# A change to a kernel

A Trainium2 kernel in Tile for eight cores. Each change is traced through the code before it is run; then its result is given, and at the end why.

## The inputs

From the reference program:

~~~python
kernel_name = 'mk_conv_attn_hybrid_d2_conv_nchw256_52d0c3'
~~~

The reference program's inputs, by name, type and shape, before any split over the cores:

~~~text
x: bfloat16 [1, 256, 48, 48]
L0_conv_Wq: bfloat16 [256, 256]
L0_conv_bq: bfloat16 [256]
L0_conv_Wk: bfloat16 [256, 256]
L0_conv_bk: bfloat16 [256]
L0_conv_Wv: bfloat16 [256, 256]
L0_conv_bv: bfloat16 [256]
L0_conv_Wo: bfloat16 [256, 256]
L0_conv_bo: bfloat16 [256]
L1_attn_W0: bfloat16 [256, 256]
L1_attn_b0: bfloat16 [256]
L1_attn_Ws: bfloat16 [256, 64]
L1_attn_bs: bfloat16 [64]
L1_attn_Wqkv: bfloat16 [256, 768]
L1_attn_bqkv: bfloat16 [768]
L1_attn_Wout: bfloat16 [256, 256]
L1_attn_bout: bfloat16 [256]
L1_ffn_Wg: bfloat16 [256, 8]
L1_ffn_bg: bfloat16 [8]
L1_ffn_W1: bfloat16 [8, 256, 1024]
L1_ffn_b1: bfloat16 [8, 1024]
L1_ffn_W2: bfloat16 [8, 1024, 256]
L1_ffn_b2: bfloat16 [8, 256]
~~~

## The kernel

This version passes the check below. Parts that the changes do not touch are left out, as marked.

~~~python
# ... lines 1 to 3 stand in the diff
from concourse.masks import make_identity
ACT = mybir.ActivationFunctionType
ALU = mybir.AluOpType
AX = mybir.AxisListType
F32 = mybir.dt.float32
BF = mybir.dt.bfloat16
I32 = mybir.dt.int32
U32 = mybir.dt.uint32
PSUM = bass.MemoryType.PSUM
GROUPS = [list(range(8))]
NPX = 2304
CAP = 128
LIMIT = 2.0 * (8.0 * 60.0) ** 2 / 1.05
T = 288
NQ = 1152
TT = 96
QT = 9
NSLOT = 81
SH = 256
XCH = ((0, 448, 288), (448, 704, 448), (1152, 704, 448), (1856, 448, 288))
def input_shard_spec():
    return {}
def kernel(tc, ins, outs):
    nc = tc.nc
    X = ins["x"].rearrange("a c h w -> (a c) (h w)")
# ... lines 29 to 32 left out
    with tc.tile_pool(name="const", bufs=1) as cp, tc.tile_pool(name="work", bufs=1) as wk, tc.tile_pool(name="psT", bufs=1, space=PSUM) as pt:
        def pj(shape, dt=F32):
            return pt.tile(shape, dt, name="pj", tag="pj")
        dum = wk.tile([1, 2], F32, name="dum")
        nc.vector.memset(dum[:], 0.0)
        nc.scalar.activation(dum[:, 1:2], dum[:, 0:1], ACT.Exp)
        rows_e = cp.tile([6, 128], BF, name="rows_e")
        nc.scalar.dma_start(out=rows_e[0:2, :], in_=w["L0_conv_bk"].rearrange("(a n) -> a n", n=128))
        nc.scalar.dma_start(out=rows_e[2:6, :].rearrange("p (d n) -> p d n", d=2), in_=w["L0_conv_bq"].rearrange("(a b n) -> a b n", b=1, n=64).broadcast_to([4, 2, 64]))
        bvb = cp.tile([128, 256], BF, name="bvb")
        nc.scalar.dma_start(out=bvb[:], in_=vec("L0_conv_bv").broadcast_to([128, 256]))
        nhalf = cp.tile([128, 3, 1], F32, name="nhalf")
        nc.vector.memset(nhalf[:], -0.5)
        xs = cp.tile([128, 2, NPX], BF, name="xs")
        for off, n, a in XCH:
            nc.sync.dma_start(out=xs[:, :, off:off + n], in_=X[:, off:off + n].rearrange("(k p) n -> p k n", p=128))
        wz = cp.tile([128, 512], BF, name="wz")
        nc.vector.memset(wz[:], 0.0)
        idb = cp.tile([128, 128], BF, name="idb")
        make_identity(nc, idb[:])
        gm = cp.tile([128, 16, 8], F32, name="gm")
        nc.gpsimd.memset(gm[:], 0.125)
        nc.gpsimd.affine_select(out=gm[:], in_=gm[:], compare_op=ALU.is_ge, fill=0.0, base=0, pattern=[[-8, 16], [0, 8]], channel_multiplier=1)
        nc.gpsimd.affine_select(out=gm[:], in_=gm[:], compare_op=ALU.is_ge, fill=0.0, base=7, pattern=[[8, 16], [0, 8]], channel_multiplier=-1)
# ... lines 57 to 59 left out
            return t
        wk_n = load2("L0_conv_Wk", 256, nc.gpsimd)
        wq_n = load2("L0_conv_Wq", 256, nc.gpsimd)
        wv_n = load2("L0_conv_Wv", 256, nc.gpsimd)
        n_act = sum(c[2] for c in XCH)
# ... lines 65 to 75 stand in the diff
        nc.gpsimd.memset(one_r[:], 1.0)
        kvo = cp.tile([128, 2, 516], BF, name="kvo")
        kva = cp.tile([128, 18, 516], BF, name="kva")
        kvs, kvg = kva[:, 0:2], [kva[:, 2:10], kva[:, 10:18]]
        def vview(t, i):
            return t[:, i, 256:516].rearrange("p (h d) -> p h d", h=4)
        for t in (kvo, kvs):
            for i in range(2):
                nc.gpsimd.memset(vview(t, i)[:, :, 64:65], 1.0)
        wo_n = load2("L0_conv_Wo", 256, nc.sync)
# ... lines 86 to 102 left out
        nc.sync.dma_start(out=bgb[:], in_=vec("L1_ffn_bg").broadcast_to([TT, 8]))
        b2n = cp.tile([8, 256], BF, name="b2n")
        nc.sync.dma_start(out=b2n[:], in_=w["L1_ffn_b2"])
        w1 = cp.tile([128, 8, 2, 1024], BF, name="w1")
        w2 = cp.tile([128, 8, 8, 256], BF, name="w2")
        junk = wk.tile([128, 512], BF, name="junk")
        stc = wk.tile([128, 4], F32, name="stc")
        aacc = [wk.tile([128, 2], F32, name="aacc%d" % c) for c in range(len(XCH) - 1)] + [stc[:, 2:4]]
        nblk = sum((n + 511) // 512 for _, n, _ in XCH)
# ... lines 112 to 133 stand in the diff
        w0T = cp.tile([128, 2, 256], BF, name="w0T")
        cole = cp.tile([128, 6], F32, name="cole")
        cols = cp.tile([128, 64], F32, name="cols")
        b0c = cp.tile([128, 2], BF, name="b0c")
        wsr = cp.tile([128, 2, 64], BF, name="wsr")
# ... lines 139 to 145 left out
        mask4 = cp.tile([128, 4, 64], BF, name="mask4")
        osb = wk.tile([128, QT, 64], BF, name="osb")
        sel0 = cp.tile([8, 128], BF, name="sel0")
        iot = cp.tile([TT, 3, 8], F32, name="iot")
        cap = cp.tile([TT, CAP], BF, name="cap")
# ... lines 151 to 156 stand in the diff
            def warm(n, ps, rhs):
                for _ in range(n):
                    nc.tensor.matmul(ps[:, 0, 0:rhs.shape[-1]], wz[:, 0:128], rhs, start=True, stop=True)
            def transpose_w(dst, src, eng, ps):
                for co in range(2):
# ... lines 162 to 192 stand in the diff
            def evac_k(dst, ps, co, eng):
                out, in_ = dst[:, :, co * 128:(co + 1) * 128], ps.rearrange("p (a n) -> p a n", a=2)
                if eng is nc.scalar:
# ... lines 196 to 239 stand in the diff
                for c in range(4):
                    u, j = divmod(4 * n + c, QT)
                    if runs and runs[-1][1] == u:
                        runs[-1][3] += 1
                    else:
                        runs.append([c, u, j, 1])
                for c, u, j, m in runs:
                    i, co = divmod(u, 2)
                    for r in range(2):
# ... lines 249 to 254 stand in the diff
                    for c in range(4):
                        u, j = divmod(4 * n + c, QT)
                        i, co = divmod(u, 2)
                        v0 = 256 + (2 * co + r) * 65
                        if j >= 7:
                            held.append((p, r, c, u, j, i, v0))
                            continue
                        for g in range(2):
                            h = slice(g * 64, g * 64 + 64)
                            nc.tensor.matmul(o[:, g, j * 65:j * 65 + 65], p[h, r, c * 128:(c + 1) * 128], key_tile(i)[h, v0:v0 + 65], start=(u == 0 and r == 0 and j == 0), stop=(u == 35 and r == 1), skip_group_check=True)
                if len(held) >= 8 or n == NSLOT - 1:
                    for p, r, c, u, j, i, v0 in held:
                        nc.tensor.matmul(o[:, 2, (j - 7) * 65:(j - 6) * 65], p[:, r, c * 128:(c + 1) * 128], key_tile(i)[:, v0:v0 + 65], start=(u == 0 and r == 0 and j == 7), stop=(u == 35 and r == 1), skip_group_check=True)
                    held.clear()
            work = {}
# ... lines 270 to 276 stand in the diff
                        nc.tensor.transpose(ps[:, m, co * 128:(co + 1) * 128], wop[:, co, m * 128:(m + 1) * 128], idb[:])
                nc.vector.tensor_copy(woT[:], ps[:])
            ksq = xs[:].rearrange("p k n -> p (k n)").rearrange("p (i n) -> p i n", n=256)
            qsq = wk.tile([128, NQ], BF, name="qsq")
            halves = cp.tile([128, 2], BF, name="halves")
# ... lines 282 to 284 left out
            def squares():
# ... lines 286 to 288 left out
                nc.gpsimd.tensor_tensor(qsq[:], qdf, qdf, ALU.mult)
                nc.gpsimd.tensor_tensor(ksq[:, 0:2], kvs[:, :, 0:256], kvs[:, :, 0:256], ALU.mult)
                for a in range(2):
                    nc.gpsimd.tensor_tensor(ksq[:, 2 + 8 * a:10 + 8 * a], kvg[a][:, :, 0:256], kvg[a][:, :, 0:256], ALU.mult)
            def norms(part):
                if part == 0:
                    nps.append(pj([128, 128]))
                    for t in range(QT):
                        nc.tensor.matmul(nps[0][:, 72 + t:73 + t], qsq[:, t * 128:(t + 1) * 128], ones[:, 0:1], start=True, stop=True)
                for i in range(6 * part, 6 * part + 6):
                    for co in range(2):
                        nc.tensor.matmul(nps[0][:, 4 * i + 2 * co:4 * i + 2 * co + 2], ksq[:, i, co * 128:(co + 1) * 128], halves[:], start=True, stop=True)
                if part == 2:
                    nc.vector.tensor_reduce(nrm[:, 0:1], nps[0][:, 0:72], AX.X, ALU.max)
                    nc.vector.tensor_reduce(nrm[:, 1:2], nps[0][:, 72:81], AX.X, ALU.max)
            def bound():
                ps = pj([1, 2, 128])
# ... lines 306 to 308 left out
                nc.vector.tensor_reduce(m2[:], ps[:], AX.X, ALU.max)
                pr = wk.tile([1, 1], F32, name="pr")
                nc.vector.tensor_tensor(pr[:], m2[:, 0, :], m2[:, 1, :], ALU.mult)
                nc.vector.tensor_single_scalar(flag[:], pr[:], LIMIT, ALU.is_le)
            def fold_s():
                ps = pj([128, 2, 64])
# ... lines 315 to 318 left out
            def center(dst, src, n):
                ps = pj([128, 1, n])
                for k in range(2):
                    nc.tensor.matmul(ps[:, 0, :], ones[:], src[:, k, :], start=k == 0, stop=k == 1)
                nc.vector.scalar_tensor_tensor(dst[:], ps[:].broadcast_to([128, 2, n]), -1.0 / 256, src[:], ALU.mult, ALU.add)
            def fold_bs():
                ps = pj([1, 64])
                for k in range(2):
                    nc.tensor.matmul(ps[:], b0c[:, k:k + 1], ws_n[:, k, :], start=k == 0, stop=k == 1)
                nc.vector.tensor_tensor(bws[:], ps[:], bs_r[:], ALU.add)
                ps = pj([TT, 64])
                nc.tensor.matmul(ps[:], ones[0:1, 0:TT], bws[:], start=True, stop=True)
                nc.vector.tensor_copy(bwsb[:], ps[:])
            def fold_qkv(c, m):
                ps = pj([128, 384])
# ... lines 334 to 336 left out
            def fold_bq(m):
                ps = pj([1, 384])
                for k in range(2):
                    nc.tensor.matmul(ps[:], b0c[:, k:k + 1], wqkv_n[:, k, m * 384:(m + 1) * 384], start=k == 0, stop=k == 1)
                nc.vector.tensor_tensor(bq2r[:, m * 384:(m + 1) * 384], ps[:], bqkv_r[:, m * 384:(m + 1) * 384], ALU.add)
            def late_cols():
                ps = pj([128, 66], BF)
                nc.tensor.transpose(ps[:], rows[:], idb[:66, :66])
                nc.vector.tensor_copy(cols[:], ps[:, 0:64])
                nc.vector.tensor_copy(b0c[:], ps[:, 64:66])
            def late_const():
# ... lines 348 to 362 left out
                nc.gpsimd.iota(cap_i[:], pattern=[[1, CAP]], base=1, channel_multiplier=0)
                nc.gpsimd.tensor_copy(cap[:], cap_i[:])
                nc.gpsimd.memset(ut[:], 1.0)
                nc.gpsimd.affine_select(out=ut[:], in_=ut[:], compare_op=ALU.is_gt, fill=0.0, base=0, pattern=[[1, TT]], channel_multiplier=-1)
                for i in range(3):
# ... lines 368 to 396 stand in the diff
                            h = slice(r * 64, r * 64 + 64)
                            nc.tensor.matmul(s[:, r, 0:256], qdf[h, j * 128:(j + 1) * 128], kc[h, 0, 0:256], start=True, stop=True)
                        nc.vector.tensor_reduce(mt[:, j, :], s[:, :, 0:256], AX.XY, ALU.max)
                    nc.vector.tensor_tensor(mx[:], mx[:], mt[:], ALU.max)
                nm = wk.tile([128, 2, 64], BF, name="nm")
                nc.vector.memset(nm[:], 0.0)
                for r in range(2):
                    nc.vector.tensor_scalar_mul(nm[:, r, 0:QT], mx[:, :, 0], -1.0)
                ps = pj([128, 128], BF)
                nc.tensor.transpose(ps[:], nm[:].rearrange("p a b -> p (a b)"), idb[:])
                nmt = wk.tile([128, 1, 128], BF, name="nmt")
                nc.vector.tensor_copy(nmt[:, 0, :], ps[:])
                pick = wk.tile([128, QT, 128], BF, name="pick")
                nc.gpsimd.memset(pick[:], 0.0)
                for r in range(2):
                    nc.gpsimd.affine_select(out=pick[:], in_=pick[:], compare_op=ALU.not_equal, fill=1.0, base=-64 * r, pattern=[[-1, QT], [0, 128]], channel_multiplier=1)
# ... lines 413 to 460 stand in the diff
                return slice(i * TT, (i + 1) * TT)
            def add_t(i, lhsT, rhs, stop=False):
                nc.tensor.matmul(ti(i), lhsT, rhs, start=False, stop=stop, skip_group_check=True)
            def add_c(c, lhsT, rhs, start=False):
                nc.tensor.matmul(accs[c][:, 0:T], lhsT, rhs, start=start, stop=False, skip_group_check=True)
            def stats(st, mv, r):
                def eps_pow(i):
                    nc.gpsimd.tensor_scalar_add(r[:, i, :], mv[:, i, 1:2], 1e-5)
                    nc.gpsimd.tensor_tensor(r[:, i, :], r[:, i, :], nhalf[0:TT, i, :], ALU.pow)
                nc.vector.bn_stats(st[:, 0, :], ti(0))
                nc.vector.bn_stats(st[:, 1, :], ti(1))
                nc.vector.bn_aggr(mv[:, 0, :], st[:, 0, :])
                eps_pow(0)
                nc.vector.bn_stats(st[:, 2, :], ti(2))
                nc.vector.bn_aggr(mv[:, 1, :], st[:, 1, :])
                eps_pow(1)
                nc.vector.bn_aggr(mv[:, 2, :], st[:, 2, :])
                eps_pow(2)
            def turn(dst, src, eng, i, pool):
                ps = pool([128, 2, TT], BF)
                for k in range(2):
# ... lines 482 to 490 stand in the diff
                    add_t(i, ones[0:1, 0:TT], bo_r[:])
# ... lines 492 to 497 stand in the diff
                    for t in range(3):
                        for a in range(2):
                            nc.tensor.matmul(ps[a * 64:(a + 1) * 64, t].rearrange("p m n -> p (m n)"), osb[:, 3 * i + t, :], idb[:, a * 64:(a + 1) * 64], start=True, stop=True)
                    (vcopy, scopy, vcopy)[i](oT[:, :, 3 * i:3 * i + 3, :].rearrange("p m t n -> p t m n"), ps[:])
                warm2(2)
# ... lines 503 to 513 left out
                tT = wk.tile([128, 2, T], BF, name="tT")
# ... lines 515 to 521 left out
                for c in range(2):
                    scopy(tT[:, c, :], accs[c][:, 0:T])
                warm2(6)
                ps = ph([TT, 3, 64])
# ... lines 526 to 528 left out
                for i in range(3):
                    nc.scalar.activation(x1[:, i, :], ti(i), ACT.Identity, bias=mv1[:, i, 0:1], scale=-1.0)
                for i in range(3):
                    nc.vector.scalar_tensor_tensor(sl[:, i, :], ps[:, i, :], r1[:, i, :], bwsb[:], ALU.mult, ALU.add)
                    nc.vector.tensor_reduce(mx[:, i, :], sl[:, i, :], AX.X, ALU.max, negate=True)
                    nc.scalar.activation(se[:, i, :], sl[:, i, :], ACT.Exp, bias=mx[:, i, :], accum_out=sm[:, i, :])
# ... lines 535 to 538 left out
                warm2(8)
                zp = pm([128, 3, 64])
                for i in range(3):
                    nc.vector.reciprocal(sm[:, i, :], sm[:, i, :])
                    nc.vector.scalar_tensor_tensor(smr[:, i, :], sm[:, i, :], -1.0, r1[:, i, :], ALU.mult, ALU.mult)
                    nc.vector.tensor_scalar(sw[:, i, :], se[:, i, :], sm[:, i, :], None, ALU.mult)
                    nc.vector.tensor_scalar(swr[:, i, :], se[:, i, :], smr[:, i, :], None, ALU.mult)
                    for c in (2, 0, 1):
                        lhsT = ones[0:TT, :] if c == 2 else x1[:, i, c * 128:(c + 1) * 128]
                        nc.tensor.matmul(zp[:, c, :], lhsT, (sw if c == 2 else swr)[:, i, :], start=i == 0 and c == 2, stop=i == 2 and c == 1, skip_group_check=True)
# ... lines 549 to 551 left out
                with tc.collective(replica_groups=GROUPS, shared_outs=[zall[:]], sems=1) as cc:
                    (recv,) = cc.sems
                    inc = cc.remote_dma_broadcast_einops(zall[:], zs[:], remote_sem=recv, repeat="R p f -> S p R f")
                    cc.wait_inc(recv, inc, acquire=[zall[:]])
                swT = wk.tile([64, T], BF, name="swT")
                ps = pm([64, T], BF)
                for i in range(3):
                    nc.tensor.transpose(ps[:, tok(i)], sw[:, i, :], idb[:TT, :TT])
                scopy(swT[:], ps[:])
                warm2(14)
                dsum, zsum = pm([128, 64]), pm([128, 2, 64])
                for r in range(8):
                    nc.tensor.matmul(dsum[:], idb[:], zall[:, r, 128:192], start=r == 0, stop=r == 7)
                for r in range(8):
                    nc.tensor.matmul(zsum[:].rearrange("p a b -> p (a b)"), idb[:], zall[:, r, 0:128], start=r == 0, stop=r == 7)
# ... lines 567 to 607 left out
                nc.vector.tensor_tensor(sd[:], sc[:], smx[:].broadcast_to([128, 4, 64]), ALU.subtract)
                scopy(vw[:, 0], vwp[0][:])
                nc.scalar.activation(sd[:], sd[:], ACT.Exp, scale=32.0 ** -0.5)
# ... lines 611 to 613 left out
                nc.vector.tensor_reduce(sz[:], sd[:], AX.X, ALU.add)
                nc.vector.reciprocal(sz[:], sz[:])
                sa = wk.tile([128, 4, 64], BF, name="sa")
                nc.vector.tensor_tensor(sa[:], sd[:], sz[:].broadcast_to([128, 4, 64]), ALU.mult)
                warm2(10)
                aT = wk.tile([128, 2, 128], BF, name="aT")
                ps = pm([128, 2, 128], BF)
                for g in range(2):
                    nc.tensor.transpose(ps[:, g, :], sa[:, 2 * g:2 * g + 2, :].rearrange("p a b -> p (a b)"), idb[:])
                vcopy(aT[:], ps[:])
                mp = pm([64, 256])
# ... lines 625 to 637 left out
                for c in range(2):
                    scopy(tT[:, c, :], accs[c][:, 0:T])
                warm2(7)
                lg = ph([TT, 3, 8])
# ... lines 642 to 644 left out
                warm2(8)
                x2 = wk.tile([TT, 3, 256], BF, name="x2")
                x2T = wk.tile([128, 2, T], BF, name="x2T")
                nmr = wk.tile([TT, 3, 1], F32, name="nmr")
                nc.vector.tensor_scalar(x2[:, 0, :], ti(0), mv2[:, 0, 0:1], r2[:, 0, :], ALU.subtract, ALU.mult)
                for i in (1, 2):
                    nc.vector.scalar_tensor_tensor(nmr[:, i, :], mv2[:, i, 0:1], -1.0, r2[:, i, :], ALU.mult, ALU.mult)
                    nc.scalar.activation(x2[:, i, :], ti(i), ACT.Identity, bias=nmr[:, i, :], scale=r2[:, i, :])
                evs = [turn(x2T, x2, scopy, i, (pm, ph, pm)[i]) for i in range(3)]
                for f in evs:
                    f()
                warm2(2)
# ... lines 657 to 659 left out
                for i in range(3):
                    nc.vector.scalar_tensor_tensor(lgs[:, i, :], lg[:, i, :], r2[:, i, :], bgb[:], ALU.mult, ALU.add)
# ... lines 662 to 668 left out
                for c in range(2):
                    nc.vector.tensor_tensor(m12[:, c], iot[:], i8f[:, :, c:c + 1].broadcast_to([TT, 3, 8]), ALU.is_equal)
                mask = wk.tile([TT, 3, 8], BF, name="mask")
                nc.vector.tensor_tensor(mask[:], m12[:, 0], m12[:, 1], ALU.add)
                dlt = wk.tile([TT, 3, 1], F32, name="dlt")
                nc.vector.tensor_tensor(dlt[:], t8[:, :, 0:1], t8[:, :, 1:2], ALU.subtract)
                dm = wk.tile([TT, 3, 8], F32, name="dm")
                nc.vector.tensor_tensor(dm[:], m12[:, 0], m12[:, 1], ALU.subtract)
                up0 = {}
                def dense_up(t):
                    hp = cyc_h([128, T])
                    for k in range(2):
# ... lines 681 to 687 stand in the diff
                        if turns[tag] % 3 == 0:
                            return pu.tile(shape, dt, name=spare, tag=spare)
                        return (pm if tag == "m" else ph)(shape, dt)
                    return f
                cyc_m, cyc_h = cyc("m", "tk0"), cyc("h", "tk1")
                dense_up(0)
                dense_up(1)
                nc.scalar.activation(dlt[:], dlt[:], ACT.Tanh, scale=0.5)
# ... lines 696 to 703 left out
                nc.vector.scalar_tensor_tensor(s1[:], rk[:, 0:3, :], 1.0, mask[:], ALU.add, ALU.mult)
                cm = wk.tile([1, 1], F32, name="cm")
                nc.vector.tensor_reduce(cm[:], rk[0:1, 3, 1:8], AX.X, ALU.max)
                fits = wk.tile([1, 1], I32, name="fits")
                def perm(s1e, shift=0.0):
                    pt_ = fp.tile([TT, 3, CAP], BF, name="perm", bufs=3)
                    for i in range(3):
                        if shift:
                            nc.vector.tensor_scalar(pt_[:, i, :], cap[:], s1e[:, i, :], -shift, ALU.subtract, ALU.is_equal)
# ... lines 713 to 715 left out
                def pick_in(pt_, eng):
# ... lines 717 to 720 left out
                    xg = fp.tile([128, 2, CAP], BF, name="xg")
                    return xg, lambda: eng(xg[:], ps[:])
                def spread_out(pt_, wcol):
# ... lines 724 to 726 left out
                    g = fp.tile([128, 1], F32, name="g")
                    nc.vector.tensor_reduce(g[:], ps[:, :, TT + wcol], AX.X, ALU.add)
                    pw = fp.tile([128, 3, TT], BF, name="pw")
                    nc.vector.tensor_scalar(pw[:], ps[:, :, 0:TT], g[:], None, ALU.mult)
                    return pw
                def expert_up(xg, w1e, bcol):
                    hs = fp.tile([128, 8, CAP], BF, name="hs")
                    for t in range(8):
                        hp = cyc_h([128, CAP])
                        for k in range(2):
                            nc.tensor.matmul(hp[:], w1e[:, k, t * 128:(t + 1) * 128], xg[:, k, :], start=k == 0, stop=k == 1)
                        nc.scalar.activation(hs[:, t, :], hp[:], ACT.Gelu, bias=bcol[:, t:t + 1])
                    return hs
                def expert_down(hs, pw, w2e):
# ... lines 741 to 743 left out
                    y = fp.tile([128, 256], BF, name="y")
# ... lines 745 to 751 left out
                nc.vector.tensor_scalar(g1[:], dlt[:], 0.5, 0.5, ALU.mult, ALU.add)
                nc.vector.tensor_tensor(dm[:], dm[:], g1[:].broadcast_to([TT, 3, 8]), ALU.mult)
                nc.vector.tensor_tensor(idw[:, :, TT:TT + 8], dm[:], m12[:, 1], ALU.add)
# ... lines 755 to 758 left out
                wdp = cyc_m([8, T], BF)
# ... lines 760 to 814 left out
            with tc.collective(replica_groups=GROUPS, shared_outs=[fall[:, 0], fall[:, 1]], sems=2) as cc:
                incs = [cc.remote_dma_broadcast_einops(fall[:, c], fo[:, c, :], remote_sem=cc.sems[c], repeat="R p f -> S p R f") for c in range(2)]
                for c in range(2):
                    cc.wait_inc(cc.sems[c], incs[c], acquire=[fall[:, c]])
            for c in range(2):
                (nc.sync, nc.scalar)[c].dma_start(out=OUT[c * 128:(c + 1) * 128, :].rearrange("p (r n) -> p r n", r=8), in_=fall[:, c])
~~~

## The check

Each version is built for the chip and then run in the instruction-level simulator with its race detector on. The run must end, and the outputs must be finite and agree with the reference within bounds. A version can fail by a data race, a semaphore race, a deadlock, NaN or inf, wrong values, a read of memory that it has not written, or a refusal by the build. The simulator fills memory that was never written with NaN and refuses most reads of bytes that still belong to an earlier tile. Tile gives a tile its slot at its first write; tiles of one tag take their slots in the order in which the code first writes them, while other ready work may be reordered; a deadlock over slots is found when the kernel is built. The race detector takes semaphore waits and drains, with what follows from them, as order. Queue order serves between TensorE's matmuls and transposes, except in the row-tile case below; on another engine it does not order a compute instruction's write after an earlier compute instruction's read, whatever the distance. It also counts as data races, when nothing orders them, two engines on one PSUM bank and 32-partition quadrant, reads included; two matmuls from different row tiles of one tiling mode into one bank and quadrant; and two Pool instructions in which different Q7 cores both read or both write the same 16 partitions, the cores being counted from each operand's start partition. A wait on an engine's compute instruction covers its earlier compute instructions. Most reads of SBUF or PSUM bytes last written under another tensor's name are refused, padding included.

## Change 1, to the kernel above

~~~diff
--- before.py
+++ after.py
@@ -1,3 +1,4 @@
+from contextlib import ExitStack
 import concourse.bass as bass
 import concourse.tile as tile
 from concourse import mybir
@@ -65,11 +66,10 @@
         gmb = cp.tile([128, 128], F32, name="gmb")
         nc.gpsimd.tensor_scalar_mul(gmb[:], gm[:].rearrange("p a b -> p (a b)"), (NPX - n_act) / NPX)
         pid = nc.sync.partition_id()
-        xc = cp.tile([128, 2, 2 * SH + T], BF, name="xc")
-        nc.sync.dma_start(out=xc[:, :, 0:SH], in_=X[:, bass.ds(pid * SH + SH, SH)].rearrange("(k p) n -> p k n", p=128))
-        nc.sync.dma_start(out=xc[:, :, 2 * SH:2 * SH + T], in_=X[:, bass.ds(pid * T, T)].rearrange("(k p) n -> p k n", p=128))
-        nc.sync.dma_start(out=xc[:, :, SH:2 * SH], in_=X[:, 0:SH].rearrange("(k p) n -> p k n", p=128))
-        xo = xc[:, :, 2 * SH:2 * SH + T]
+        xo = cp.tile([128, 2, T], BF, name="xo")
+        nc.sync.dma_start(out=xo[:], in_=X[:, bass.ds(pid * T, T)].rearrange("(k p) n -> p k n", p=128))
+        xk = cp.tile([128, 2, SH], BF, name="xk")
+        nc.sync.dma_start(out=xk[:], in_=X[:, bass.ds(pid * SH + SH, SH)].rearrange("(k p) n -> p k n", p=128))
         ones = cp.tile([128, 128], BF, name="ones")
         nc.gpsimd.memset(ones[:], 1.0)
         one_r = cp.tile([1, T], BF, name="one_r")
@@ -112,22 +112,10 @@
         b0st = wk.tile([128, nblk, 6], F32, name="b0st")
         b1st = wk.tile([128, len(XCH), 6], F32, name="b1st")
         st1 = wk.tile([128, 2], F32, name="st1")
-        blk = 0
-        for c, (off, n, a) in enumerate(XCH):
-            nc.scalar.activation(junk[:, 0:a], xs[:, 1, off:off + a], ACT.Copy, scale=1.0 / NPX, accum_out=aacc[c][:, 0:1])
-            nc.scalar.activation(junk[:, 0:a], xs[:, 1, off:off + a], ACT.Square, scale=1.0 / 48.0, accum_out=aacc[c][:, 1:2])
-            m = (n + 511) // 512
-            for j in range(m):
-                nc.vector.bn_stats(b0st[:, blk, :], xs[:, 0, off + j * (n // m):off + (j + 1) * (n // m)])
-                blk += 1
-            nc.vector.bn_stats(b1st[:, c, :], xs[:, 1, off + a:off + n])
-        for d, b in ((stc, b0st), (st1, b1st)):
-            nc.vector.bn_aggr(d[:, 0:2], b[:])
-            nc.vector.scalar_tensor_tensor(d[:, 1:2], d[:, 0:1], d[:, 0:1], d[:, 1:2], ALU.mult, ALU.add)
         xn = cp.tile([128, 2, 2 * SH + T], BF, name="xn")
         qd = cp.tile([128, QT, 4, 32], BF, name="qd")
         qdf = qd[:].rearrange("p t h n -> p (t h n)")
-        wqT = cp.tile([128, 2, 256], BF, name="wqT")
+        wqT = cp.tile([128, 2, 4, 128], BF, name="wqT")
         wkT = cp.tile([128, 2, 256], BF, name="wkT")
         wvT = cp.tile([128, 2, 256], BF, name="wvT")
         woT = cp.tile([128, 2, 256], BF, name="woT")
@@ -151,6 +139,9 @@
         ut = cp.tile([TT, TT], BF, name="ut")
         idw = cp.tile([TT, 3, TT + 8], BF, name="idw")
         idf = cp.tile([128, 128], F32, name="idf")
+        engines = {mybir.EngineType.PE, mybir.EngineType.Activation, mybir.EngineType.DVE}
+        po_ = tc.tile_pool(name="psO", bufs=1, space=PSUM, side="right")
+        po = po_.__enter__()
         with tc.tile_pool(name="psA", bufs=2, space=PSUM) as pa, tc.tile_pool(name="pexp", bufs=7) as pe:
             def big(shape=(128, 2, 512), dt=F32):
                 return pa.tile(list(shape), dt, name="s", tag="s")
@@ -162,31 +153,6 @@
                     for ci in range(2):
                         nc.tensor.transpose(ps[:, ci, co * 128:(co + 1) * 128], src[:, co, ci * 128:(ci + 1) * 128], idb[:])
                 eng(dst[:], ps[:])
-            op = pa.tile([128, 3, 512], F32, name="o", tag="o", bufs=1)
-            wps = big()
-            warm(13, wps, wz[:])
-            warm(4, wps, xs[:, 0, XCH[2][0]:XCH[2][0] + 512])
-            ps = pj([128, 6])
-            nc.tensor.matmul(ps[:], rows_e[:], idb[:6, :6], start=True, stop=True)
-            nc.vector.tensor_copy(cole[:], ps[:])
-            gps = op[:, 0, 0:4]
-            gmf = gm[:].rearrange("p a b -> p (a b)")
-            for c in range(len(XCH) - 1):
-                nc.tensor.matmul(gps[:, 2:4], gmf, aacc[c][:], start=c == 0, stop=False, skip_group_check=True)
-            nc.tensor.matmul(gps, gmf, stc[:], start=False, stop=False, skip_group_check=True)
-            nc.tensor.matmul(gps[:, 2:4], gmb[:], st1[:], start=False, stop=True, skip_group_check=True)
-            gs = wk.tile([128, 2, 2], F32, name="gs")
-            nc.vector.tensor_copy(gs[:].rearrange("p a b -> p (a b)"), gps)
-            ve = wk.tile([128, 2, 1], F32, name="gve")
-            nc.vector.tensor_tensor(ve[:], gs[:, :, 0:1], gs[:, :, 0:1], ALU.mult)
-            nc.vector.scalar_tensor_tensor(ve[:], gs[:, :, 1:2], 1e-5, ve[:], ALU.add, ALU.subtract)
-            gr = wk.tile([128, 2, 1], F32, name="gr")
-            nc.gpsimd.tensor_tensor(gr[:], ve[:], nhalf[:, 0:2, :], ALU.pow)
-            transpose_w(wkT, wk_n, nc.scalar.copy, pj([128, 2, 256], BF))
-            transpose_w(wqT, wq_n, nc.scalar.copy, big([128, 2, 256], BF))
-            transpose_w(wvT, wv_n, nc.scalar.copy, pj([128, 2, 256], BF))
-            for h in range(2):
-                nc.vector.tensor_scalar(xn[:, h], xc[:, h], gs[:, h, 0:1], gr[:, h, :], ALU.subtract, ALU.mult)
             def proj_k(ps, off, co):
                 for k in range(2):
                     nc.tensor.matmul(ps, wkT[:, k, co * 128:(co + 1) * 128], xn[:, k, off:off + SH], start=k == 0, stop=k == 1)
@@ -196,44 +162,12 @@
                     nc.scalar.activation(out, in_, ACT.Identity, bias=cole[:, co:co + 1])
                 else:
                     eng.tensor_scalar_add(out, in_, cole[:, co:co + 1])
-            def proj_v(dst, ps, off, i):
-                for k in range(2):
-                    nc.tensor.matmul(ps, xn[:, k, off + i * 128:off + (i + 1) * 128], wvT[:, k, :], start=k == 0, stop=k == 1)
-                nc.vector.tensor_tensor(vview(dst, i)[:, :, 0:64], ps.rearrange("p (h d) -> p h d", h=4), bvb[:].rearrange("p (h d) -> p h d", h=4), ALU.add)
-            sa_, sb_ = big(), big()
-            qps = [op[:, 0, 0:T], op[:, 1, 0:T], op[:, 2, 0:T], pj([128, 512])[:, 0:T]]
-            proj_k(sa_[:, 0, 0:SH], SH, 0)
-            evac_k(kvs, sa_[:, 0, 0:SH], 0, nc.vector)
-            for h in range(4):
-                for k in range(2):
-                    for d in range(2):
-                        nc.tensor.matmul(qps[h][d * 64:(d + 1) * 64, :], wqT[:, k, h * 64:(h + 1) * 64], xn[:, k, 2 * SH:2 * SH + T], start=k == 0, stop=k == 1)
-                out, in_ = qd[:, :, h, :], qps[h].rearrange("p (t n) -> p t n", n=32)
-                if h % 2 == 0:
-                    nc.scalar.activation(out, in_, ACT.Identity, bias=cole[:, 2 + h:3 + h])
-                else:
-                    nc.vector.tensor_scalar_add(out, in_, cole[:, 2 + h:3 + h])
-            for co in range(2):
-                proj_k(sb_[:, 0, co * SH:(co + 1) * SH], 0, co)
-                evac_k(kvo, sb_[:, 0, co * SH:(co + 1) * SH], co, nc.vector)
-            for i in range(2):
-                proj_v(kvo, sb_[:, 1, i * 256:(i + 1) * 256], 0, i)
-            for i in range(2):
-                proj_v(kvs, pj([128, 512])[:, 0:256], SH, i)
-            proj_k(sa_[:, 1, 0:SH], SH, 1)
-            evac_k(kvs, sa_[:, 1, 0:SH], 1, nc.vector)
-            with tc.collective(replica_groups=GROUPS, shared_outs=kvg, sems=2) as cc:
-                incs = [cc.remote_dma_broadcast_einops(kvg[i], kvo[:, i, :], remote_sem=cc.sems[i], repeat="R p f -> S p R f") for i in range(2)]
+            def proj_v(dst, ps, off):
                 for i in range(2):
-                    cc.wait_inc(cc.sems[i], incs[i], acquire=[kvg[i]])
-            nc.gpsimd.tensor_copy(w1[:, :, 0, 0:1], kvg[1][:, :, 0:1])
-            nc.gpsimd.tensor_copy(w2[:, :, 0, 0:1], kvg[1][:, :, 0:1])
-            for e in range(8):
-                nc.sync.dma_start(out=w1[:, e], in_=w["L1_ffn_W1"][e].rearrange("(k p) n -> p k n", p=128))
-                nc.sync.dma_start(out=w2[:, e], in_=w["L1_ffn_W2"][e].rearrange("(k p) n -> p k n", p=128))
-            o = pa.tile([128, 3, 512], F32, name="o", tag="o", bufs=1)
-            def key_tile(i):
-                return kva[:, i, :]
+                    for k in range(2):
+                        nc.tensor.matmul(ps[:, i * 256:(i + 1) * 256], xn[:, k, off + i * 128:off + (i + 1) * 128], wvT[:, k, :], start=k == 0, stop=k == 1)
+                for i in range(2):
+                    nc.vector.tensor_tensor(vview(dst, i)[:, :, 0:64], ps[:, i * 256:(i + 1) * 256].rearrange("p (h d) -> p h d", h=4), bvb[:].rearrange("p (h d) -> p h d", h=4), ALU.add)
             def scores(n):
                 s = big()
                 runs = []
@@ -249,6 +183,92 @@
                         h = slice(r * 64, r * 64 + 64)
                         nc.tensor.matmul(s[:, r, c * 128:(c + m) * 128], key_tile(i)[h, co * 128:(co + 1) * 128], qdf[h, j * 128:(j + m) * 128], start=True, stop=True)
                 return s
+            def key_tile(i):
+                return kva[:, i, :]
+            ss = {}
+            op = po.tile([128, 3, 512], F32, name="o", tag="o")
+            with tc.manual_schedule(engines=engines):
+                wps = big()
+                warm(13, wps, wz[:])
+                blk = 0
+                for c, (off, n, a) in enumerate(XCH):
+                    nc.scalar.activation(junk[:, 0:a], xs[:, 1, off:off + a], ACT.Copy, scale=1.0 / NPX, accum_out=aacc[c][:, 0:1])
+                    nc.scalar.activation(junk[:, 0:a], xs[:, 1, off:off + a], ACT.Square, scale=1.0 / 48.0, accum_out=aacc[c][:, 1:2])
+                    m = (n + 511) // 512
+                    for j in range(m):
+                        nc.vector.bn_stats(b0st[:, blk, :], xs[:, 0, off + j * (n // m):off + (j + 1) * (n // m)])
+                        blk += 1
+                    nc.vector.bn_stats(b1st[:, c, :], xs[:, 1, off + a:off + n])
+                for d, b in ((stc, b0st), (st1, b1st)):
+                    nc.vector.bn_aggr(d[:, 0:2], b[:])
+                for d in (stc, st1):
+                    nc.vector.scalar_tensor_tensor(d[:, 1:2], d[:, 0:1], d[:, 0:1], d[:, 1:2], ALU.mult, ALU.add)
+                warm(4, wps, xs[:, 0, XCH[2][0]:XCH[2][0] + 512])
+                ps = pj([128, 6])
+                nc.tensor.matmul(ps[:], rows_e[:], idb[:6, :6], start=True, stop=True)
+                nc.vector.tensor_copy(cole[:], ps[:])
+                gps = op[:, 0, 0:4]
+                gmf = gm[:].rearrange("p a b -> p (a b)")
+                for c in range(len(XCH) - 1):
+                    nc.tensor.matmul(gps[:, 2:4], gmf, aacc[c][:], start=c == 0, stop=False, skip_group_check=True)
+                transpose_w(wkT, wk_n, nc.scalar.copy, op[:, 1, 0:256].bitcast(BF).rearrange("p (k n) -> p k n", k=2))
+                nc.tensor.matmul(gps, gmf, stc[:], start=False, stop=False, skip_group_check=True)
+                nc.tensor.matmul(gps[:, 2:4], gmb[:], st1[:], start=False, stop=True, skip_group_check=True)
+                wqp = big()
+                for ci in range(2):
+                    for co in range(2):
+                        nc.tensor.matmul(wqp[:, ci, co * 256:(co + 1) * 256], wq_n[:, co, ci * 128:(ci + 1) * 128], idb[:].rearrange("p (h a n) -> p h a n", h=2, a=1).broadcast_to([128, 2, 2, 64]), start=True, stop=True)
+                gs = wk.tile([128, 2, 2], F32, name="gs")
+                ve = wk.tile([128, 2, 1], F32, name="gve")
+                gr = wk.tile([128, 2, 1], F32, name="gr")
+                nc.vector.tensor_copy(gs[:].rearrange("p a b -> p (a b)"), gps)
+                nc.vector.tensor_tensor(ve[:], gs[:, :, 0:1], gs[:, :, 0:1], ALU.mult)
+                nc.vector.scalar_tensor_tensor(ve[:], gs[:, :, 1:2], 1e-5, ve[:], ALU.add, ALU.subtract)
+                for h in range(2):
+                    nc.gpsimd.tensor_tensor(gr[:, h, :], ve[:, h, :], nhalf[:, h, :], ALU.pow)
+                wqf = wqT[:].rearrange("p k h n -> p k (h n)")
+                nc.scalar.copy(wqf[:, 0], wqp[:, 0])
+                nc.vector.tensor_copy(wqf[:, 1], wqp[:, 1])
+                transpose_w(wvT, wv_n, nc.scalar.copy, op[:, 2, 0:256].bitcast(BF).rearrange("p (k n) -> p k n", k=2))
+                wps = big()
+                warm(4, wps, wz[:, 0:256])
+                for h in range(2):
+                    nc.vector.tensor_scalar(xn[:, h, SH:2 * SH], xs[:, h, 0:SH], gs[:, h, 0:1], gr[:, h, :], ALU.subtract, ALU.mult)
+                    nc.vector.tensor_scalar(xn[:, h, 2 * SH:2 * SH + T], xo[:, h, :], gs[:, h, 0:1], gr[:, h, :], ALU.subtract, ALU.mult)
+                sa_ = wps
+                proj_k(sa_[:, 0, 0:SH], SH, 0)
+                evac_k(kvs, sa_[:, 0, 0:SH], 0, nc.vector)
+                for h in range(2):
+                    nc.vector.tensor_scalar(xn[:, h, 0:SH], xk[:, h, :], gs[:, h, 0:1], gr[:, h, :], ALU.subtract, ALU.mult)
+                qps = [op[:, 0, 0:T], op[:, 1, 0:T], op[:, 2, 0:T], pj([128, 512])[:, 0:T]]
+                for h in range(4):
+                    for k in range(2):
+                        nc.tensor.matmul(qps[h], wqT[:, k, h, :], xn[:, k, 2 * SH:2 * SH + T], start=k == 0, stop=k == 1)
+                    out, in_ = qd[:, :, h, :], qps[h].rearrange("p (t n) -> p t n", n=32)
+                    if h % 2 == 0:
+                        nc.scalar.activation(out, in_, ACT.Identity, bias=cole[:, 2 + h:3 + h])
+                    else:
+                        nc.vector.tensor_scalar_add(out, in_, cole[:, 2 + h:3 + h])
+                proj_k(sa_[:, 1, 0:SH], SH, 1)
+                proj_k(op[:, 0, 0:SH], 0, 0)
+                proj_k(op[:, 1, 0:SH], 0, 1)
+                evac_k(kvo, op[:, 1, 0:SH], 1, nc.scalar)
+                evac_k(kvs, sa_[:, 1, 0:SH], 1, nc.vector)
+                evac_k(kvo, op[:, 0, 0:SH], 0, nc.vector)
+                ss[0] = scores(0)
+                proj_v(kvo, pj([128, 512])[:], 0)
+                proj_v(kvs, op[:, 2, :], SH)
+                ss[1] = scores(1)
+            with tc.collective(replica_groups=GROUPS, shared_outs=kvg, sems=2) as cc:
+                incs = [cc.remote_dma_broadcast_einops(kvg[i], kvo[:, i, :], remote_sem=cc.sems[i], repeat="R p f -> S p R f") for i in range(2)]
+                for i in range(2):
+                    cc.wait_inc(cc.sems[i], incs[i], acquire=[kvg[i]])
+            nc.gpsimd.tensor_copy(w1[:, :, 0, 0:1], kvg[1][:, :, 0:1])
+            nc.gpsimd.tensor_copy(w2[:, :, 0, 0:1], kvg[1][:, :, 0:1])
+            for e in range(8):
+                nc.sync.dma_start(out=w1[:, e], in_=w["L1_ffn_W1"][e].rearrange("(k p) n -> p k n", p=128))
+                nc.sync.dma_start(out=w2[:, e], in_=w["L1_ffn_W2"][e].rearrange("(k p) n -> p k n", p=128))
+            o = po.tile([128, 3, 512], F32, name="o", tag="o")
             held = []
             def pv(n, p):
                 for r in range(2):
@@ -270,7 +290,7 @@
             def wo_T():
                 wop = wk.tile([128, 2, 256], BF, name="wop")
                 for co in range(2):
-                    nc.gpsimd.tensor_copy(wop[:, co, :].rearrange("p (m a d) -> p m a d", a=2, m=2), wo_n[:, co, :].rearrange("p (a m d) -> p m a d", a=2, m=2))
+                    nc.vector.tensor_copy(wop[:, co, :].rearrange("p (m a d) -> p m a d", a=2, m=2), wo_n[:, co, :].rearrange("p (a m d) -> p m a d", a=2, m=2))
                 ps = pj([128, 2, 256], BF)
                 for co in range(2):
                     for m in range(2):
@@ -368,29 +388,29 @@
                     nc.gpsimd.tensor_copy(idw[:, i, 0:TT], idb[0:TT, 0:TT])
             work[14] = [squares]
             for t in range(3):
-                work[32 + 2 * t] = [lambda t=t: norms(t)]
-            work[40] = [bound]
+                work[66 + t] = [lambda t=t: norms(t)]
+            work[70] = [bound]
             late = [late_cols, late_const, wo_T, lambda: transpose_w(w0T, w0_n, nc.vector.tensor_copy, pj([128, 2, 256], BF)), fold_s, lambda: center(wsf, wsr, 64), fold_bs, lambda: center(wgf, wg_n, 8)]
             late += [lambda c=c, m=m: fold_qkv(c, m) for c in range(2) for m in range(2)] + [lambda: fold_bq(0), lambda: fold_bq(1)]
             for i, f in enumerate(late):
                 work.setdefault(12 + 4 * i, []).append(f)
-            ss = {0: scores(0), 1: scores(1)}
-            for n in range(NSLOT):
-                p = pe.tile([128, 2, 512], BF, name="p")
-                nc.scalar.activation(p[:], ss.pop(n)[:], ACT.Exp, scale=0.125)
-                if n + 2 < NSLOT:
-                    ss[n + 2] = scores(n + 2)
-                pv(n, p)
-                for f in work.get(n, ()):
-                    f()
+            with tc.manual_schedule(engines=engines):
+                for n in range(NSLOT):
+                    p = pe.tile([128, 2, 512], BF, name="p")
+                    nc.scalar.activation(p[:], ss.pop(n)[:], ACT.Exp, scale=0.125)
+                    if n + 2 < NSLOT:
+                        ss[n + 2] = scores(n + 2)
+                    pv(n, p)
+                    for f in work.get(n, ()):
+                        f()
             safe = nc.values_load(flag[0:1, 0:1], min_val=0, max_val=1)
             with tc.If(safe < 1):
                 mx = wk.tile([128, QT, 1], F32, name="gmx")
                 mt = wk.tile([128, QT, 1], F32, name="gmt")
                 nc.vector.memset(mx[:], -3.0e38)
-                kc = wk.tile([128, 1, 516], BF, name="kc")
+                kc = wk.tile([128, 1, 256], BF, name="kc")
                 with tc.For_i(0, 18, 1) as t:
-                    nc.vector.tensor_copy(kc[:], kva[:, bass.ds(t, 1), :])
+                    nc.vector.tensor_copy(kc[:], kva[:, bass.ds(t, 1), 0:256])
                     for j in range(QT):
                         s = big()
                         for r in range(2):
@@ -413,48 +433,41 @@
                 nc.vector.tensor_tensor(pick[:], pick[:], nmt[:].broadcast_to([128, QT, 128]), ALU.mult)
                 pf = pick[:].rearrange("p t n -> p (t n)")
                 nc.vector.memset(o[:], 0.0)
+                kh = wk.tile([128, 1, 128], BF, name="kh")
+                vh = wk.tile([128, 1, 130], BF, name="vh")
                 with tc.For_i(0, 18, 1) as t:
-                    nc.vector.tensor_copy(kc[:], kva[:, bass.ds(t, 1), :])
-                    for co in range(2):
+                    with tc.For_i(0, 2, 1) as co:
+                        nc.vector.tensor_copy(kh[:], kva[:, bass.ds(t, 1), bass.ds(co * 128, 128)])
+                        nc.vector.tensor_copy(vh[:], kva[:, bass.ds(t, 1), bass.ds(co * 130 + 256, 130)])
                         for c in (0, 4, 8):
                             m = min(4, QT - c)
                             q = slice(c * 128, (c + m) * 128)
                             s = big()
                             for r in range(2):
                                 h = slice(r * 64, r * 64 + 64)
-                                nc.tensor.matmul(s[:, r, 0:m * 128], kc[h, 0, co * 128:(co + 1) * 128], qdf[h, q], start=True, stop=False)
+                                nc.tensor.matmul(s[:, r, 0:m * 128], kh[h, 0, :], qdf[h, q], start=True, stop=False)
                                 nc.tensor.matmul(s[:, r, 0:m * 128], ones[h, :], pf[h, q], start=False, stop=True)
                             p = pe.tile([128, 2, 512], BF, name="p")
                             nc.scalar.activation(p[:, :, 0:m * 128], s[:, :, 0:m * 128], ACT.Exp, scale=0.125)
                             for r in range(2):
-                                v0 = 256 + (2 * co + r) * 65
                                 for x in range(m):
                                     j = c + x
                                     b, y = (0, j) if j < 7 else (2, j - 7)
-                                    nc.tensor.matmul(o[:, b, y * 65:y * 65 + 65], p[:, r, x * 128:(x + 1) * 128], kc[:, 0, v0:v0 + 65], start=False, stop=False, skip_group_check=True)
-            rd = wk.tile([128, QT, 1], F32, name="rd")
-            os_ = wk.tile([128, 7, 65], F32, name="os")
-            f = "p a b -> p (a b)"
-            o2 = o[:, 2, 0:130].rearrange("p (j d) -> p j d", d=65)
-            nc.scalar.copy(os_[:].rearrange(f), o[:, 1, 0:455])
-            nc.vector.tensor_tensor(os_[:].rearrange(f), o[:, 0, 0:455], os_[:].rearrange(f), ALU.add)
-            nc.vector.reciprocal(rd[:, 0:7], os_[:, :, 64:65])
-            nc.vector.reciprocal(rd[:, 7:9], o2[:, :, 64:65])
-            nc.vector.tensor_tensor(osb[:, 0:7], os_[:, :, 0:64], rd[:, 0:7].broadcast_to([128, 7, 64]), ALU.mult)
-            nc.vector.tensor_tensor(osb[:, 7:9], o2[:, :, 0:64], rd[:, 7:9].broadcast_to([128, 2, 64]), ALU.mult)
-        with tc.tile_pool(name="psB", bufs=2, space=PSUM) as pb, tc.tile_pool(name="psU", bufs=1, space=PSUM) as pu, tc.tile_pool(name="ffn", bufs=2) as fp:
+                                    nc.tensor.matmul(o[:, b, y * 65:y * 65 + 65], p[:, r, x * 128:(x + 1) * 128], vh[:, 0, r * 65:r * 65 + 65], start=False, stop=False, skip_group_check=True)
+        with tc.tile_pool(name="psU", bufs=1, space=PSUM) as pu, tc.tile_pool(name="ffn", bufs=2) as fp, ExitStack() as late_pools:
+            tk = [pu.tile([128, 512], F32, name="tk%d" % i, tag="tk%d" % i) for i in range(2)]
+            accs = [pj([128, 512]), pu.tile([128, 512], F32, name="pu", tag="pu")]
+            turns = {"m": 0, "h": 0}
             def pm(shape, dt=F32):
                 return pb.tile(shape, dt, name="m", tag="m")
             def ph(shape, dt=F32):
-                return pb.tile(shape, dt, name="hp", tag="hp")
+                turns["p"] = turns.get("p", 0) + 1
+                return (pu, pb)[turns["p"] % 2].tile(shape, dt, name="hp", tag="hp", bufs=1)
             def warm2(n, ps=None):
                 if ps is None:
                     ps = ph([128, 256])[:]
                 for _ in range(n):
                     nc.tensor.matmul(ps, wz[:, 0:128], wz[:, 0:256], start=True, stop=True)
-            pm([128, 512]), pm([128, 512]), ph([128, 512]), ph([128, 512])
-            tk = [pu.tile([128, 512], F32, name="tk%d" % i, tag="tk%d" % i) for i in range(2)]
-            accs = [pj([128, 512]), pu.tile([128, 512], F32, name="pu", tag="pu")]
             def ti(i):
                 return tk[i // 2][0:TT, (i % 2) * 256:(i % 2) * 256 + 256]
             def tok(i):
@@ -482,9 +495,8 @@
                     nc.tensor.transpose(ps[:, k, :], src[:, i, k * 128:(k + 1) * 128], idb[:TT, :TT])
                 return lambda: eng(dst[:, :, tok(i)], ps[:])
             vcopy, scopy = nc.vector.tensor_copy, nc.scalar.copy
-            engines = {mybir.EngineType.PE, mybir.EngineType.Activation, mybir.EngineType.DVE}
             with tc.manual_schedule(engines=engines):
-                warm2(7, tk[1][:, 256:512])
+                warm2(5, tk[1][:, 256:512])
                 for i in range(3):
                     for k in range(2):
                         nc.tensor.matmul(ti(i)[:, k * 128:(k + 1) * 128], xo[:, k, tok(i)], idb[:], start=(i % 2 == 0 and k == 0), stop=False, skip_group_check=True)
@@ -492,6 +504,20 @@
                 for c in range(2):
                     add_c(c, idb[:], xo[:, c, :], start=True)
                     add_c(c, bo_r[:, c * 128:(c + 1) * 128], one_r[:])
+                rd = wk.tile([128, QT, 1], F32, name="rd")
+                os_ = wk.tile([128, 7, 65], F32, name="os")
+                f = "p a b -> p (a b)"
+                o2 = o[:, 2, 0:130].rearrange("p (j d) -> p j d", d=65)
+                nc.scalar.copy(os_[:].rearrange(f), o[:, 1, 0:455])
+                nc.vector.tensor_tensor(os_[:].rearrange(f), o[:, 0, 0:455], os_[:].rearrange(f), ALU.add)
+                nc.vector.reciprocal(rd[:, 0:7], os_[:, :, 64:65])
+                nc.vector.reciprocal(rd[:, 7:9], o2[:, :, 64:65])
+                nc.vector.tensor_tensor(osb[:, 0:7], os_[:, :, 0:64], rd[:, 0:7].broadcast_to([128, 7, 64]), ALU.mult)
+                nc.vector.tensor_tensor(osb[:, 7:9], o2[:, :, 0:64], rd[:, 7:9].broadcast_to([128, 2, 64]), ALU.mult)
+                warm2(6, pu.tile([128, 256], F32, name="hp", tag="hp", bufs=1)[:])
+            po_.__exit__(None, None, None)
+            pb = late_pools.enter_context(tc.tile_pool(name="psB", bufs=2, space=PSUM, side="right"))
+            with tc.manual_schedule(engines=engines):
                 oT = wk.tile([128, 2, QT, 32], BF, name="oT")
                 for i in range(3):
                     ps = (pm, pm, ph)[i]([128, 3, 2, 32])
@@ -681,7 +707,6 @@
                         nc.tensor.matmul(hp[:], w1[:, 0, k, t * 128:(t + 1) * 128], x2T[:, k, :], start=k == 0, stop=k == 1)
                     up0[t] = fp.tile([128, T], BF, name="hf", bufs=8)
                     nc.scalar.activation(up0[t][:], hp[:], ACT.Gelu, bias=cols[:, t:t + 1])
-                turns = {"m": 0, "h": 0}
                 def cyc(tag, spare):
                     def f(shape, dt=F32):
                         turns[tag] += 1
~~~

### Trace

1. The hunks, in order.
- `ExitStack` is imported.
- `xc` becomes `xo` [128,2,288] and `xk` [128,2,256]; shared columns 0:256 now come from `xs`.
- The statistics loop moves into a manual block. `wqT` grows to [128,2,4,128].
- Pool `po` (tag `o`, right side) is opened outside `psA`.
- The preparation block is rewritten in manual order, reusing `op` banks and the `s` slots. `scores(0)` and `scores(1)` move before the collective.
- `wo_T` copies on VectorE.
- `norms` move to slots 66 to 68 and `bound` to 70; the attention loop becomes manual.
- In the fallback, `kc` shrinks, `kh` and `vh` appear, and `co` becomes a dynamic loop.
- The tail opens `psU` before `po` closes and `psB` after. `ph` alternates two one-slot tags. The `o` evacuation moves into a manual block.
- The later `turns` assignment goes.

2. PSUM space. With `psA` open: `pj` 1 bank, `o` 3 (6 KiB), `s` 2 x 2 = 4, total 8. After `psA`: `pj` 1, `o` 3, `psU` holding `tk0`, `tk1`, `pu`, `hp` 4, total 8. After `po_.__exit__`: `pj` 1, `psU` 4, `psB` with `m` 2 and `hp` 1, total 8. `po` and `psB` are on the right, so `psU` below them need not close first. `late_pools` is the last manager in its `with`, so `psB` closes before `psU`. Exactly full each time.

3. SBUF. `xc` was 3200 bytes; `xo` 1152 plus `xk` 1024 is 1024 less. `wqT` goes from 1024 to 2048, 1024 more. `kc` goes from 1032 to 512, with `kh` 256 and `vh` 260. At a 32-byte granule both sides are 1056. Net growth is nil.

4. Are the three input ranges of `xn` right? `xn[:, h, SH:2*SH]` reads `xs[:, h, 0:SH]`, written by the first `XCH` chunk (0 to 448). `xn[:, h, 2*SH:...]` reads `xo`, and `xn[:, h, 0:SH]` reads `xk`, whose DMA takes `pid * SH + SH`. These are the old contents of the three parts. The later overwrite of `xs` as `ksq` is a tracked write after read. The tail's `xo[:, k, tok(i)]` finds the same shape.

5. Query weights. `wqp[:, ci, co*256:(co+1)*256]` receives `wq_n[:, co, ci*128:...]` transposed, against an identity viewed [128,2,2,64] with a zero step. For co=0 the columns are head 0 twice, then head 1 twice; co=1 gives heads 2 and 3. The flattened `wqf[:, k]` is 512 wide, matching `wqp[:, k]`, so `wqT[:, k, h, :]` yields 128 output rows with head h in both halves, as the two 64-row matmuls did. Both `co` matmuls use `start=True` in one bank. The Trainium skill's PSUM page says `first_mm` clears bits and not data, and nothing accumulates here. The output is a 2-D view of 256 and the moving operand a 4-D view of 256 elements. Counts agree; whether a builder check compares ranks is not shown, a remaining risk.

6. Banks of `op`. Bank 0: `gps` columns 2:4 start at c=0; then `gps` 0:4 without start overwrites 0:2 and adds at 2:4; then `gmb` adds. The `wkT` transposes between them go to bank 1, so their clear cannot touch bank 0. `op[:, 1, 0:256].bitcast(BF)` is 512 two-byte elements, dense, with even runs, so every pair is an aligned word. Banks 1 and 2 are copied by ScalarE before `qps[1]` and `qps[2]` start there. `qps[0]` follows the `gs` copy of bank 0. Every reuse is a tracked dependency within one tensor, and each begins with `start=True`.

7. Slots of `s`. Tile 1 (`wps`, warm only), tile 2 (`wqp`), tile 3 (`wps` again, also `sa_`) takes slot 1 when the warm matmuls end. Tile 4 (`scores(0)`) takes slot 2 after both `wqf` copies. Tile 5 (`scores(1)`) takes slot 1 after `evac_k(kvs, sa_[:, 1, ...], 1, nc.vector)`, earlier in VectorE order. `pj`: the `cole` tile, `qps[3]`, then the `kvo` value tile, each read by VectorE before the next is needed. No cycle.

8. Can the early scores read unwritten keys? n=0 covers u=0, j=0..3; n=1 covers j=4..7 of u=0. Both use `key_tile(0)` columns 0:128 and `qdf`: written by the first `evac_k(kvs, ..., 0, ...)` and the four `qd` evacuations. Nothing gathered is read yet.

9. Attention loop in manual order. At n=0, `scores(2)` needs tile 4 back, freed by the Exp just issued. Held tiles: n=1 and 2 give four entries, n=4 gives four more and flushes, so `p` from 1 to 4 is kept; ten columns span at most four slots against `bufs=7`. At n=80 the flush is forced. `o` takes the slot of `op` after `proj_v(kvs, op[:, 2, :], SH)`, and its first matmul per bank has start.

10. `norms` keeps one `pj` tile from 66 to 68. `late` has 14 entries, the last at 12 + 52 = 64, so no other `pj` tile falls inside. `bound` at 70 follows the reductions. `flag` is written before `values_load`.

11. Fallback. `vh` takes `co*130 + 256`, 130 wide; old `v0 = 256 + (2*co + r)*65` equals its column `r*65`. `kh` takes `co*128`. `o` is set to 0 first, the seed that is safe without start.

12. Tail. `pb` is read inside `ph`, and no `ph` is called before it is bound: both `warm2` calls of the first block pass a target. The `o` reads (ScalarE bank 1, VectorE banks 0 and 2) precede `po_.__exit__`.

13. Does the alternation close a cycle? On the printed calls, `lg = ph(...)` is call n, `warm2(8)` n+1, and `turn` for i=1 n+2, which lands on the slot of `lg`. The reader of `lg` is the later `lgs[:, i, :]` line. So TensorE waits there for VectorE. VectorE meets only the `x2` and `nmr` lines first, needing `ti`, `mv2` and `r2`, and `lgs` needs `lg` and `bgb`. Nothing of that depends on `turn(1)`; the evacuations are on ScalarE. Lines 657 to 659 are left out. On per-engine order the wait resolves; an order kept across engines would lock here.

14. The earlier `ps = ph([TT, 3, 64])` is read before the following `warm2(8)` line, so it is free by call n+2. Lines 567 to 607, where `vwp` is made, are left out, and a long-lived `hp` tile there cannot be counted. `cyc_h` sends every third tile to `tk1` and alternates the rest; each dense or expert tile is read by the next Gelu, so that closes.

15. `wo_T` on VectorE: bf16 views of SBUF, same index order, legal. Splitting `gr` by h leaves each Q7 core on its own partitions.

16. Weighing. No certain fault was found. The riskiest new access is the `turn(1)` write into the slot of `lg`, closed by the independent `scalar_tensor_tensor(lgs[:, i, :], lg[:, i, :], ...)` on VectorE. Next are unseen `ph` uses, as a slot deadlock, and the rank of the `wqp` operand, as a refusal. The forecast is a pass, with deadlock the chief alternative.

Verdict before the run: it passes the check (chance of passing: 70 in 100).

### Result

The version passed the check.

## Why change 1 passed

A near version deadlocked:

~~~text
concourse.bass_interp.DeadlockException: Deadlock detected!
Tile pj_1225 (needed by I-1226, InstMatmult from kernel.py::347) is waiting for a slot of tag 'pj' (without tag= or offset=, a tile's tag is its name) of pool 'psT' (bufs=1); all of that tag's slots are held by pj_1126.
If the tiles on a line above must be live at the same time, raise bufs= for their tag or give some of them another tag.
Core 0, ins I-1227, InstMatmult from kernel.py::347 deadlocked waiting for instruction I-1226, InstMatmult from kernel.py::347 to start in instruction I-1227
[cut]
~~~

From that version to this one:

~~~diff
--- before.py
+++ after.py
@@ -389,6 +389,6 @@
             work[14] = [squares]
             for t in range(3):
-                work[33 + 2 * t] = [lambda t=t: norms(t)]
-            work[42] = [bound]
+                work[66 + t] = [lambda t=t: norms(t)]
+            work[70] = [bound]
             late = [late_cols, late_const, wo_T, lambda: transpose_w(w0T, w0_n, nc.vector.tensor_copy, pj([128, 2, 256], BF)), fold_s, lambda: center(wsf, wsr, 64), fold_bs, lambda: center(wgf, wg_n, 8)]
             late += [lambda c=c, m=m: fold_qkv(c, m) for c in range(2) for m in range(2)] + [lambda: fold_bq(0), lambda: fold_bq(1)]
~~~

`psT` has `bufs=1`, so all `pj` tiles share one slot. `nps[0]` is a `pj` tile written first in `norms(0)` and last read by the reductions under `part == 2`. `with tc.manual_schedule(engines=engines)` now keeps the attention loop in written order on TensorE, so no other `pj` tile may be written between those parts. `late` has 14 entries at `12 + 4 * i`, the last at 64; `norms` at 66, 67, 68 and `bound` at 70 all come after them.

In the near version the parts stood at 33, 35 and 37. `fold_bs`, entry 6, runs at 36. Its first matmul needs the slot that `nps[0]` holds, while the release needs `norms(2)`, queued behind that matmul. The message says `pj_1225` waits for a slot held by `pj_1126`. The holder is `nps[0]`, the last `pj` tile written before slot 36, and line 347 (line 327 of the starting kernel, moved down 20 by the diff) is the first matmul of `fold_bs`. I-1227, from the same line as I-1226, fits its two-trip `k` loop. The rule comes from the message (one slot, held) and the code.

The starting kernel also put `center` at 32 behind `norms(0)`, but its loop had no manual schedule, so later `norms` work could likely go first. The build stops there; nothing reaches a chip.

The trace in hindsight. Step 10 decided it: with the last of 14 `late` entries at 64, "no other `pj` tile falls inside" slots 66 to 68. It did not say that a `pj` tile inside would lock TensorE, and step 16 ranked the slot of `lg` as riskiest instead.

Step 9, "ten columns span at most four slots": columns 7 to 17 are eleven; four slots still holds, so `bufs=7` suffices.

The pass settles, for this build, step 5's doubt about the operand's rank and steps 13 and 14's doubts about `hp` slots. Step 13 leaned on left-out lines 657 to 659 and on a guess about order across engines; step 14 on left-out lines 567 to 607.

To carry over. When a loop moves under a manual schedule, list each tile of a one-slot tag that stays live over several trips, and check that no other tile of that tag is first written by the same ordered engine ahead of work on that engine that the first one's release needs.
